# A change to a kernel

A Trainium2 kernel in Tile. Each change is traced through the code before it is run; then its result is given, and at the end why.

## The inputs

From the reference program:

~~~python
kernel_name = 'mk_adaln_d2_jaxref_r8_9ab8e8'
~~~

The reference program's inputs, by name, type and shape:

~~~text
L0_attn_x: float32 [2, 512, 512]
L0_attn_wq: float32 [512, 512]
L0_attn_wk: float32 [512, 128]
L0_attn_wv: float32 [512, 128]
L0_attn_wo: float32 [512, 512]
L0_ffn_A_w: float32 [512, 512]
L0_ffn_B_w: float32 [512, 512]
L0_ffn_Wq_w: float32 [16, 512]
L0_ffn_keys: float32 [64, 16]
L0_c: float32 [2, 512]
L0_wmod: float32 [512, 3072]
L1_attn_codes_attn: int32 [4, 512, 512]
L1_attn_scales_attn: float32 [4, 512, 8]
L1_attn_codes_gu: int32 [2, 1792, 512]
L1_attn_scales_gu: float32 [2, 1792, 8]
L1_attn_codes_down: int32 [512, 1792]
L1_attn_scales_down: float32 [512, 28]
L1_attn_lora_A_h: float32 [6, 16, 512]
L1_attn_lora_A_down: float32 [16, 1792]
L1_attn_lora_B_attn: float32 [4, 512, 16]
L1_attn_lora_B_gu: float32 [2, 1792, 16]
L1_attn_lora_B_down: float32 [512, 16]
L1_ffn_gate_q: int32 [1792, 512]
L1_ffn_gate_absmax: float32 [14336]
L1_ffn_up_q: int32 [1792, 512]
L1_ffn_up_absmax: float32 [14336]
L1_ffn_down_q: int32 [512, 1792]
L1_ffn_down_absmax: float32 [14336]
L1_c: float32 [2, 512]
L1_wmod: float32 [512, 3072]
~~~

## The kernel

This version passes the check below. Parts that the changes do not touch are left out, as marked.

~~~python
from contextlib import ExitStack
import numpy as np
import concourse.bass as bass
import concourse.tile as tile
from concourse import mybir
from concourse.masks import make_identity
from concourse._compat import with_exitstack
F32 = mybir.dt.float32
F32R = mybir.dt.float32r
BF16 = mybir.dt.bfloat16
I32 = mybir.dt.int32
AF = mybir.ActivationFunctionType
ALU = mybir.AluOpType
AX = mybir.AxisListType
PSUM = bass.MemoryType.PSUM
P = 128
D = 512
S = 512
KC = D // P
NB = 2
M = 1792
MC = M // P
# ... lines 23 to 32 stand in the diff
AHEAD = 3
H_V = True
CHAINS = {
    "T": [
        ("T", 0.11966442316770554, -0.7024359107017517),
        ("A", 1.0, -0.35479098558425903),
# ... lines 39 to 60 left out
        ("K", 0.011478287167847157, 0.06810200959444046),
    ],
}
FUNCS = {"S": AF.Sin, "T": AF.Tanh, "A": AF.Abs}
@with_exitstack
def adaln_kernel(ctx: ExitStack, tc: tile.TileContext, io: dict, out: bass.AP):
# ... lines 67 to 93 stand in the diff
    mask_h = cst.tile([P, 2, P], BF16, name="mask_h")
    nc.gpsimd.memset(idhalf, 0.0)
    nc.gpsimd.memset(mask_h, 0.0)
    for gg in range(2):
        for r in range(2):
# ... lines 99 to 107 stand in the diff
    for n, c in CHAINS.items():
# ... lines 109 to 119 stand in the diff
        if vector:
            nc.vector.tensor_copy(hi, src)
# ... lines 122 to 131 stand in the diff
                next(gen)
            except StopIteration as e:
                return e.value
    def run(*gens):
        gens = list(gens)
        while gens:
            for g_ in list(gens):
                if next(g_, StopIteration) is StopIteration:
                    gens.remove(g_)
    def some(gen, n):
        for _ in range(n):
# ... lines 143 to 188 stand in the diff
        nc.vector.scalar_tensor_tensor(mag, mag, 0.25, pf, ALU.max, ALU.max)
        nc.vector.tensor_scalar(gf, pf, 0.0, 2.0, ALU.is_ge, ALU.mult)
        nc.vector.scalar_tensor_tensor(gf, gf, -1.0, mag, ALU.add, ALU.mult)
        yield
        gts = []
        for b in range(NB):
            pg = bank(f"pg{name}{b}", tag)
            for k in range(KC):
                matmul(pg[:, k * P : (k + 1) * P], gf[:, k, b : b + 1].to_broadcast([P, P]), ident, start=True, stop=True)
            gt = xp.tile([P, D], F32, tag=f"gate{g}{b}", name=f"gate{name}{b}")
            nc.scalar.copy(gt, pg)
# ... lines 200 to 206 stand in the diff
            nc.vector.bn_stats(st[:, t, :], xt[4 * b + t])
            nc.vector.bn_aggr(mv[:, t, :], st[:, t, :])
        rs = wk.tile([P, 4], F32, tag="rs", name=f"rs{tag}{b}")
        nc.gpsimd.tensor_scalar(rs, mv[:, :, 1], 1e-5, None, ALU.add)
        nc.gpsimd.tensor_tensor(rs, rs, nhalf.to_broadcast([P, 4]), ALU.pow)
        xns, hh, hl = [], [], []
        for t in range(4):
# ... lines 214 to 228 stand in the diff
    nres = [0]
    def residual(t, pd, gate):
        nres[0] += 1
        tmp = page("e", f"rt{nres[0]}")
# ... lines 233 to 239 stand in the diff
                nc.scalar.activation(v, src, FUNCS[o[0]], bias=cbias[chain][:, i : i + 1], scale=o[1])
            elif o[0] == "U":
                nc.vector.tensor_scalar(v, src, o[1], None, ALU.max)
            else:
                nc.vector.tensor_scalar(v, src, o[1], o[2], ALU.max, ALU.add)
            src = v
            if i % 2:
                yield
# ... lines 248 to 280 stand in the diff
            ab = pool.tile([P, 2, D], F32, tag="lab", name=f"lab{n}", bufs=1)
            at, bt = ab[0:n, 0, :], ab[0:n, 1, :]
            nc.sync.dma_start(at, a)
# ... lines 284 to 298 stand in the diff
        nc.vector.tensor_scalar_mul(lb, lb, 1.0 / 3.0)
        for hf in range(2):
            wah, wal = [pool.tile([P, KC, 256], F32R, tag=f"wa{o}", name=f"wa{o}{hf}") for o in range(2)]
            for j in range(3):
                c_t = load_codes(io["codes_qkv"][j, hf], f"a{j}{hf}")
                v = yield from table(c_t, f"a{j}{hf}", "T")
                v3 = v.rearrange("p (c w) -> p c w", c=16)
                nc.vector.scalar_tensor_tensor(v3, v3, -1.0, sn[:, hf, j, :].unsqueeze(2).to_broadcast([P, 16, 64]), ALU.max, ALU.mult)
# ... lines 307 to 313 stand in the diff
                        vv = v[:, mm * D : (mm + 1) * D]
                        nc.vector.tensor_tensor(vv, vv, pl, ALU.add)
                else:
                    nc.gpsimd.tensor_tensor(wsum, wsum, v, ALU.add)
# ... lines 318 to 383 stand in the diff
        for gg in range(2):
# ... lines 385 to 396 stand in the diff
            mx = ap_.tile([P, 2, 4, 4], F32, tag="mx", name=f"mx{s}")
            for t in range(4):
                nk = (t + 1) * P
                per = 512 // nk
                for h0 in range(0, 4, per):
                    p1 = pair(f"p1{s}{t}{h0}")
                    pv1 = p1[:, :, 0 : per * nk].rearrange("p g (j n) -> p g j n", j=per)
                    for r in range(2):
                        for gg in range(2):
                            rows = slice(64 * gg, 64 * gg + 64)
                            pinned(pv1[:, gg, :, nk - P : nk], idhalf[rows, r, :], mask_h[rows, r, :].unsqueeze(1).to_broadcast([64, per, P]), start=(r == 0), stop=False, skip_group_check=True)
                    for j in range(per):
                        for gg in range(2):
# ... lines 410 to 560 stand in the diff
        qr = page("c", f"qr{b}")[0:16, :]
        nc.scalar.copy(qr, pr[0:16, :])
        psr = bank(f"psr{b}")
        for t in range(4):
            nc.tensor.matmul(psr[:, 64 * t : 64 * t + 64], qr[:, t * P : (t + 1) * P], keysT, start=True, stop=True)
        sc_ = fp.tile([P, 4, 64], F32, tag="rsc", name=f"rsc{b}")
        nc.scalar.copy(sc_, psr[:, 0:256].rearrange("p (t e) -> p t e", t=4))
        s2 = fp.tile([P, 4, 64], F32, tag="rs2", name=f"rs2{b}")
# ... lines 569 to 589 left out
        for t in range(4):
            pz = bank(f"pz{b}{t}")
            for k in range(KC):
                mm3(pz, hh[k][:, t * P : (t + 1) * P], hl[k][:, t * P : (t + 1) * P], wa[0][:, k, :], wa[1][:, k, :], k == 0, k == KC - 1)
            zg = page("c", f"zg{b}{t}")
            nc.vector.tensor_tensor(zg.rearrange("p (e r) -> p e r", r=8), pz.rearrange("p (e r) -> p e r", r=8), gt[:, t, :].unsqueeze(2).to_broadcast([P, 64, 8]), ALU.mult)
            yield
            pt = bank(f"pzt{b}{t}")
            for k in range(KC):
                nc.tensor.transpose(pt[:, k * P : (k + 1) * P], zg[:, k * P : (k + 1) * P], ident)
# ... lines 600 to 606 stand in the diff
            yield
    def stacked3(src, rows, n, low, pool, name):
        r = pool.tile([rows, n], F32R, name=name)
        lo = slice(32 * low, 32 * low + rows - 64)
        for o in range(0, n, D):
            f = page("c", f"f{name}{o}")[0:rows, 0 : min(D, n - o)]
            rr = r[:, o : min(n, o + D)]
            nc.sync.dma_start(f, src[:, o : min(n, o + D)])
# ... lines 615 to 618 left out
    order = []
    for tag in "af":
        for j0, j1 in PARTS:
            order += [(tag, "g", j) for j in range(j0, j1)] + [(tag, "d", jj) for jj in range(j0 // 2, j1 // 2)]
    made = {}
    def make(u):
        tag, kind, j = u
        name = f"{kind}{tag}{j}"
# ... lines 627 to 633 stand in the diff
        w = wtile(f"w{name}").rearrange("p k n -> p (k n)")
        wh, wl = w[:, 0:1024], w[:, 1024:2048]
        split(v, wh, wl, GU_V)
        return wh, wl
    def weights(u, ahead=None):
        n = order.index(u) + (AHEAD if ahead is None else ahead)
        while len(made) <= min(n, len(order) - 1):
            made[order[len(made)]] = make(order[len(made)])
# ... lines 642 to 648 stand in the diff
            for k in range(KC):
                mm3(po, mt[0][:, k, i * P : (i + 1) * P], mt[1][:, k, i * P : (i + 1) * P], hh[k], hl[k], k == 0, k == KC - 1)
            pos.append(po)
            yield
        for k in range(KC):
# ... lines 654 to 660 stand in the diff
            residual(4 * b + t, px, ga1[b])
            yield
        pu = bank(f"pu{b}")
        for k in range(KC):
            mm3(pu[0:96, :], agu[0][:, k, :], agu[1][:, k, :], hh[k], hl[k], k == 0, k == KC - 1)
        u3 = lp.tile([96, S], F32R, name=f"u3{b}")
# ... lines 667 to 681 stand in the diff
    finish(attention(1))
    weights(order[0])
    def swiglu(tag, xs, gate_of, hm, done=None):
        for j0, j1 in PARTS:
            hs = {}
            for j in range(j0, j1):
                wh, wl = weights((tag, "g", j))
                for b in range(NB):
# ... lines 690 to 701 left out
                    hh = hm.tile([P, S], F32R, tag="hmh", name=f"hmh{tag}{j}{b}", bufs=NH)
                    hl = hm.tile([P, S], F32R, tag="hml", name=f"hml{tag}{j}{b}", bufs=NH)
# ... lines 704 to 706 left out
            for jj in range(j0 // 2, j1 // 2):
                w = weights((tag, "d", jj))
                for i in range(2):
                    wd[2 * jj + i] = w[0][:, i * D : (i + 1) * D], w[1][:, i * D : (i + 1) * D]
            for b in range(NB):
                for t in range(4):
                    pd = bank(f"pd{tag}{j0}{b}{t}")
                    for j in range(j0, j1):
                        mm3(pd, hs[j, b][0][:, t * P : (t + 1) * P], hs[j, b][1][:, t * P : (t + 1) * P], wd[j][0], wd[j][1], j == j0, j == j1 - 1)
# ... lines 716 to 730 stand in the diff
def lay_out(inputs):
    g = {k: np.asarray(v) for k, v in inputs.items()}
    a = {}
    a["x"] = g["L0_attn_x"].reshape(NB * S, D)
    for l in range(2):
        a[f"L{l}_c"] = g[f"L{l}_c"].T.reshape(KC, P, 2).transpose(1, 0, 2)
        a[f"L{l}_wmod"] = g[f"L{l}_wmod"]
    for n in ("wq", "wk", "wv", "wo"):
# ... lines 739 to 782 left out
def kernel(**inputs):
# ... lines 784 to 786 left out
    arrays, io = {}, {}
    for name, a in lay_out(inputs).items():
        arrays[f"in_{name}"] = a
        io[name] = nc.dram_tensor(f"in_{name}", a.shape, mybir.dt.from_np(a.dtype), kind="ExternalInput").ap()
# ... lines 791 to 795 left out
~~~

## The check

Each version is built for the chip and then run in the instruction-level simulator with its race detector on. The run must end, and the outputs must be finite and agree with the reference within bounds. A version can fail by a data race, a semaphore race, a deadlock, NaN or inf, wrong values, a read of memory that it has not written, or a refusal by the build. The simulator fills memory that was never written with NaN and refuses most reads of bytes that still belong to an earlier tile. Tile gives a tile its slot at its first write; tiles of one tag take their slots in the order in which the code first writes them, while other ready work may be reordered; a deadlock over slots is found when the kernel is built.

## Change 1, to the kernel above

~~~diff
--- before.py
+++ after.py
@@ -23,10 +23,9 @@
 NEG = -3.0e38
 PAGES = {"a": 4, "b": 2, "c": 2, "e": 2}
 NH = 7
-NE = 8
+NE = 6
 NS = 3
-NR = 11
-LAG = 3
+LAG = 2
 LEAD = 16
 FIRST = 4
 GU_V = False
@@ -67,27 +66,49 @@
     nc = tc.nc
     cst = ctx.enter_context(tc.tile_pool(name="cst", bufs=1))
     xp = ctx.enter_context(tc.tile_pool(name="xp", bufs=1))
-    w8 = ctx.enter_context(tc.tile_pool(name="w8", bufs=6))
     wk = ctx.enter_context(tc.tile_pool(name="wk", bufs=2))
-    mtp = ctx.enter_context(ExitStack())
+    hp = ctx.enter_context(tc.tile_pool(name="hp", bufs=1))
+    w8 = ctx.enter_context(tc.tile_pool(name="w8", bufs=1))
+    dqa = ctx.enter_context(tc.tile_pool(name="dqa", bufs=1))
     dr = ctx.enter_context(tc.tile_pool(name="dr", bufs=2, space=bass.MemoryType.DRAM))
+    mid = ctx.enter_context(ExitStack())
+    mg = mid.enter_context(tc.tile_pool(name="mg", bufs=1, side="right"))
     latt = ctx.enter_context(ExitStack())
     psp = [latt.enter_context(tc.tile_pool(name="ps", bufs=1, space=PSUM))]
-    PAIRS = {"pp": 3, "av": 1}
-    BANKS = {"pp": 6, "av": 2}
-    def pair(name, tag="pp"):
-        return psp[0].tile([P, 2, 512], F32, tag=tag, name=name, bufs=PAIRS[tag])
+    BANKS = {"pp": 6, "w": 2}
+    def pair(name):
+        return psp[0].tile([P, 2, 512], F32, tag="pp", name=name, bufs=3)
     def bank(name, tag="pp"):
-        if len(psp) == 1:
-            return pair(name, tag)[:, 0, :]
-        return psp[1].tile([P, 512], F32, tag="s" + tag, name=name, bufs=BANKS[tag])
+        if len(psp) == 2:
+            return psp[1].tile([P, 512], F32, tag="s" + tag, name=name, bufs=BANKS[tag])
+        if tag == "pp":
+            return pair(name)[:, 0, :]
+        return psp[0].tile([P, 512], F32, tag=tag, name=name, bufs=1)
     apool = [None, "page_a", PAGES["a"]]
     def page(tag, name):
         if tag == "a":
             return apool[0].tile([P, D], F32, tag=apool[1], name=name, bufs=apool[2])
         return wk.tile([P, D], F32, tag=f"page_{tag}", name=name, bufs=PAGES[tag])
-    def wtile(name):
-        return w8.tile([P, KC, D], F32R, tag="w8", name=name)
+    def hpage(name):
+        return hp.tile([P, S], F32R, tag="h", name=name, bufs=16)
+    class Ring:
+        def __init__(self, shape, dtype, tag, n, pool):
+            self.shape, self.dtype, self.tag = shape, dtype, tag
+            self.parts, self.at = [(pool, n)], 0
+        def more(self, pool, n):
+            self.parts.append((pool, n))
+            self.at = 0
+        def __call__(self, name):
+            i = self.at % sum(n for _, n in self.parts)
+            self.at += 1
+            for j, (pool, n) in enumerate(self.parts):
+                if i < n:
+                    return pool.tile(self.shape, self.dtype, tag=f"{self.tag}{j}", name=name, bufs=n)
+                i -= n
+    wtile = Ring([P, KC, D], F32R, "w8", 4, w8)
+    vtile = Ring([P, 1024], F32, "v", 2, dqa)
+    ctile = Ring([P, 1024], I32, "codes", 1, dqa)
+    stile = Ring([P, 1024], F32, "scl", 1, dqa)
     ident = cst.tile([P, P], F32, name="ident")
     make_identity(nc, ident)
     idhalf = cst.tile([P, 2, P], BF16, name="idhalf")
@@ -99,9 +120,6 @@
             rows = slice(64 * gg, 64 * gg + 64)
             nc.gpsimd.affine_select(idhalf[rows, r, :], idhalf[rows, r, :], pattern=[[-1, P]], compare_op=ALU.not_equal, fill=1.0, base=64 * r, channel_multiplier=1)
             nc.gpsimd.affine_select(mask_h[rows, r, :], mask_h[rows, r, :], pattern=[[-1, P]], compare_op=ALU.is_ge, fill=NEG, base=64 * r, channel_multiplier=1)
-    sel = cst.tile([P, 2], F32, name="sel")
-    for b in range(2):
-        nc.vector.tensor_reduce(sel[:, b : b + 1], ident.rearrange("p (j r) -> p r j", r=32)[:, b : b + 1, :], AX.X, ALU.add)
     nhalf = cst.tile([P, 1], F32, name="nhalf")
     nc.gpsimd.memset(nhalf, -0.5)
     cbias = {n: cst.tile([P, len(c)], F32, name=f"cbias{n}") for n, c in CHAINS.items()}
@@ -109,11 +127,6 @@
         for i, o in enumerate(c):
             if o[0] in FUNCS:
                 nc.gpsimd.memset(cbias[n][:, i : i + 1], o[2])
-    xt = []
-    for t in range(8):
-        x_t = xp.tile([P, D], F32, name=f"x{t}")
-        nc.sync.dma_start(x_t, io["x"][t * P : (t + 1) * P, :])
-        xt.append(x_t)
     identr = cst.tile([P, P], F32R, name="identr")
     nc.vector.tensor_copy(identr, ident)
     def split(src, hi, lo, vector=False):
@@ -122,10 +135,19 @@
         else:
             nc.scalar.copy(hi, src)
         nc.vector.tensor_tensor(lo, src, hi, ALU.subtract)
-    def mm3(dst, ah, al, bh, bl, start=True, stop=True):
-        nc.tensor.matmul(dst, ah, bh, start=start, stop=False)
-        nc.tensor.matmul(dst, ah, bl, start=False, stop=False)
-        nc.tensor.matmul(dst, al, bh, start=False, stop=stop)
+    def mm3(dst, ah, al, bh, bl, start=True, stop=True, matmul=nc.tensor.matmul):
+        matmul(dst, ah, bh, start=start, stop=False)
+        matmul(dst, ah, bl, start=False, stop=False)
+        matmul(dst, al, bh, start=False, stop=stop)
+    chain = [None]
+    def pin(m):
+        if chain[0] is not None:
+            tc.add_manual_dep(m.ins, chain[0].name, mybir.DependencyInfo(mybir.DependencyClass.NoSync, mybir.DependencyReason.DATA), reason="order of the two passes and of what is made beside")
+        chain[0] = m.ins
+    def pinned(*args, **kw):
+        pin(nc.tensor.matmul(*args, **kw))
+    def pinned_transpose(*args):
+        pin(nc.tensor.transpose(*args))
     def finish(gen):
         while True:
             try:
@@ -143,46 +165,41 @@
             if next(gen, StopIteration) is StopIteration:
                 return
             yield
-    def mods_start(layer):
-        ct = wk.tile([P, KC, 2], F32, name=f"ct{layer}", bufs=1)
-        nc.sync.dma_start(ct, io[f"L{layer}_c"])
-        sc = wk.tile([P, KC, 32], F32, name=f"sc{layer}", bufs=1)
-        nc.gpsimd.memset(sc, 0.0)
-        nc.scalar.activation(sc[:, :, 0:2], ct, AF.Silu)
-        return sc
-    parts = [(0, 0), (0, 1), (0, 2), (0, 3), (0, 4), (0, 5), (1, 0), (1, 1), (1, 3), (1, 4)]
+    sct = []
+    def mods_start():
+        for layer in range(2):
+            ct = wk.tile([P, KC, 2], F32, name=f"ct{layer}", bufs=1)
+            nc.sync.dma_start(ct, io[f"L{layer}_c"])
+            sct.append(ct)
+    parts = [(l, n, c) for l, n in ((0, 2), (0, 3), (0, 4), (0, 5), (1, 0), (1, 1), (1, 2), (1, 3), (1, 4), (1, 5)) for c in range(KC)]
     loaded, wmp = [], []
+    def wm_of(layer, n, c, w):
+        return io[f"L{layer}_wmod"].rearrange("(k p) n -> p k n", p=P)[:, :, n * D + c * P : n * D + c * P + w]
     def load_mod():
         if parts:
-            layer, n = parts.pop(0)
-            halves = []
-            for i in range(2):
-                wm = wmp[-1].tile([P, 2, D], F32, tag="wm", name=f"wm{layer}_{n}{i}", bufs=2)
-                nc.sync.dma_start(wm, io[f"L{layer}_wmod"].rearrange("(k p) n -> p k n", p=P)[:, 2 * i : 2 * i + 2, n * D : (n + 1) * D])
-                halves.append(wm)
-            loaded.append(halves)
-    def mod(name, sc, matmul, tag):
-        wm = loaded.pop(0)
-        pm = bank(f"pm{name}", tag)
-        for k in range(KC):
-            matmul(pm[32 * k : 32 * k + 32, :], sc[:, k, :], wm[k // 2][:, k % 2, :], start=True, stop=True, tile_position=(0, 32 * k))
-        load_mod()
-        strip = page("e", f"strip{name}")
-        nc.scalar.copy(strip, pm)
-        yield
+            layer, n, c = parts.pop(0)
+            wm = wmp[-1].tile([P, KC, P], F32, tag="wm", name=f"wm{layer}_{n}{c}", bufs=2)
+            nc.sync.dma_start(wm, wm_of(layer, n, c, P))
+            loaded.append(wm)
+    def mod(layer, name, matmul, tag):
         pf = bank(f"pf{name}", tag)
-        for k in range(KC):
-            matmul(pf[:, 2 * k : 2 * k + 2], strip[:, k * P : (k + 1) * P], sel, start=True, stop=True)
+        for c in range(KC):
+            wm = loaded.pop(0)
+            for k in range(KC):
+                matmul(pf[:, 2 * c : 2 * c + 2], wm[:, k, :], sct[layer][:, k, :], start=(k == 0), stop=(k == KC - 1))
+            load_mod()
+            if c < KC - 1:
+                yield
         return pf[:, 0 : 2 * KC].rearrange("p (k b) -> p k b", k=KC)
-    def mods_ss(name, sc, matmul=nc.tensor.matmul, tag="pp"):
+    def mods_ss(layer, name, matmul=nc.tensor.matmul, tag="w"):
         ss = cst.tile([P, 2, KC, 2], F32, name=f"ss{name}")
         for i in range(2):
-            pf = yield from mod(f"{name}{i}", sc, matmul, tag)
+            pf = yield from mod(layer, f"{name}{i}", matmul, tag)
             nc.vector.tensor_scalar_add(ss[:, i], pf, float(i))
             yield
         return ss
-    def mods_gate(name, g, sc, matmul=nc.tensor.matmul, tag="pp"):
-        pf = yield from mod(name, sc, matmul, tag)
+    def mods_gate(layer, name, g, matmul=nc.tensor.matmul, tag="w"):
+        pf = yield from mod(layer, name, matmul, tag)
         mag = cst.tile([P, KC, 2], F32, name=f"mag{name}")
         gf = cst.tile([P, KC, 2], F32, name=f"gf{name}")
         nc.vector.tensor_scalar(mag, pf, -1.0, None, ALU.mult)
@@ -200,7 +217,7 @@
             gts.append(gt)
             yield
         return gts
-    def layernorm_T(b, ss, tag, alloc):
+    def layernorm_T(b, ss, tag, transpose=nc.tensor.transpose, bk="pp"):
         st = wk.tile([P, 4, 6], F32, tag="st", name=f"st{tag}{b}")
         mv = wk.tile([P, 4, 2], F32, tag="mv", name=f"mv{tag}{b}")
         for t in range(4):
@@ -214,15 +231,15 @@
             xn = page("a", f"xn{tag}{b}{t}")
             nc.vector.tensor_scalar(xn, xt[4 * b + t], mv[:, t, 0:1], rs[:, t : t + 1], ALU.subtract, ALU.mult)
             xns.append(xn)
-            yield
+        yield
         for k in range(KC):
-            pt = bank(f"pt{tag}{b}{k}")
+            pt = bank(f"pt{tag}{b}{k}", bk)
             for t in range(4):
-                nc.tensor.transpose(pt[:, t * P : (t + 1) * P], xns[t][:, k * P : (k + 1) * P], ident)
+                transpose(pt[:, t * P : (t + 1) * P], xns[t][:, k * P : (k + 1) * P], ident)
             hk = page("b", f"hk{tag}{b}{k}")
             nc.scalar.activation(hk, pt, AF.Identity, bias=ss[:, 0, k, b : b + 1], scale=ss[:, 1, k, b : b + 1])
-            hh.append(alloc(f"hh{tag}{b}{k}"))
-            hl.append(alloc(f"hl{tag}{b}{k}"))
+            hh.append(hpage(f"hh{tag}{b}{k}"))
+            hl.append(hpage(f"hl{tag}{b}{k}"))
             split(hk, hh[k], hl[k])
             yield
         return hh, hl
@@ -233,7 +250,7 @@
         nc.vector.tensor_tensor(tmp, pd, gate, ALU.mult)
         nc.gpsimd.tensor_tensor(xt[t], xt[t], tmp, ALU.add)
     def table(codes, name, chain):
-        v = dq.tile([P, 1024], F32, tag="v", name=f"v{name}", bufs=3)
+        v = vtile(f"v{name}")
         src = codes
         for i, o in enumerate(CHAINS[chain]):
             if o[0] in FUNCS:
@@ -248,33 +265,41 @@
         nc.vector.scalar_tensor_tensor(v, codes, 7.0, v, ALU.subtract, ALU.mult)
         return v
     def load_codes(codes_ap, name):
-        c_t = dq.tile([P, 1024], I32, tag="codes", name=f"c{name}", bufs=2)
+        c_t = ctile(f"c{name}")
         nc.sync.dma_start(c_t, codes_ap)
         return c_t
     def dequant(codes_ap, scales_ap, name, chain):
         c_t = load_codes(codes_ap, name)
-        s_t = dq.tile([P, 1024], F32, tag="scl", name=f"s{name}", bufs=2)
+        s_t = stile(f"s{name}")
         for r in range(2):
             nc.sync.dma_start(s_t[64 * r : 64 * r + 64, :], scales_ap[r : r + 1, :].to_broadcast([64, 1024]))
         v = yield from table(c_t, name, chain)
         nc.vector.scalar_tensor_tensor(v, v, -1.0, s_t, ALU.max, ALU.mult)
         return v
-    def load_w(name, n, dst=None):
+    def load_w(name, n, dst=None, stage=None):
         src = io[name].rearrange("(k p) n -> p k n", p=P)
         if n == D:
-            wh, wl = wtile(f"wh_{name}"), wtile(f"wl_{name}")
-            for k in range(KC):
-                f = page("c", f"w_{name}{k}")
-                nc.sync.dma_start(f, src[:, k, :])
-                split(f, wh[:, k, :], wl[:, k, :])
+            wh, wl = dst or (wtile(f"wh_{name}"), wtile(f"wl_{name}"))
+            for i in range(2):
+                if stage:
+                    f2 = stage(f"w_{name}{i}")
+                    nc.sync.dma_start(f2, src[:, 2 * i : 2 * i + 2, :])
+                for j in range(2):
+                    k = 2 * i + j
+                    if stage:
+                        f = f2[:, j, :]
+                    else:
+                        f = page("c", f"w_{name}{k}")
+                        nc.sync.dma_start(f, src[:, k, :])
+                    split(f, wh[:, k, :], wl[:, k, :])
         else:
             wh, wl = dst
             f = page("c", f"w_{name}")[:, 0 : KC * n].rearrange("p (k n) -> p k n", k=KC)
             nc.sync.dma_start(f, src)
             split(f, wh, wl)
         return wh, wl
-    def merged(mt, pool):
-        sn = cst.tile([P, 2, 3, 16], F32, name="sn")
+    def merged(pool):
+        sn = pool.tile([P, 2, 3, 16], F32, name="sn")
         nc.sync.dma_start(sn, io["scales_qkv"])
         nc.vector.tensor_scalar_mul(sn, sn, 1.0 / 3.0)
         def lora(n, a, b):
@@ -284,15 +309,17 @@
             nc.sync.dma_start(bt, b)
             return at, bt
         a3, b3 = lora(16, io["A_o"], io["B_oT"])
-        woh, wol = wtile("woh"), wtile("wol")
+        woh = wol = None
         for hf in range(2):
             v = yield from dequant(io["codes_o"][hf], io["scales_o"][hf], f"o{hf}", "T")
             for mm in range(2):
                 mcc = 2 * hf + mm
-                pl = bank(f"plo{mcc}", "av")
+                pl = bank(f"plo{mcc}", "w")
                 nc.tensor.matmul(pl, a3[:, mcc * P : (mcc + 1) * P], b3, start=True, stop=True)
                 vv = v[:, mm * D : (mm + 1) * D]
                 nc.vector.tensor_tensor(vv, vv, pl, ALU.add)
+                if woh is None:
+                    woh, wol = wtile("woh"), wtile("wol")
                 split(vv, woh[:, mcc, :], wol[:, mcc, :])
                 yield
         la, lb = lora(48, io["A_qkv"], io["B_qkvT"])
@@ -307,7 +334,7 @@
                 if j == 0:
                     wsum = v
                     for mm in range(2):
-                        pl = bank(f"pl{hf}{mm}", "av")
+                        pl = bank(f"pl{hf}{mm}", "w")
                         for i in range(2):
                             mcc = 2 * mm + i
                             nc.tensor.matmul(pl[:, 256 * i : 256 * i + 256], lb[:, mcc * P : (mcc + 1) * P], la[:, 256 * hf : 256 * hf + 256], start=True, stop=True)
@@ -318,66 +345,89 @@
                 yield
             split(wsum.rearrange("p (m i) -> p m i", m=4), wah, wal)
             yield
+            while not mt:
+                yield
             for ii in range(2):
                 i = 2 * hf + ii
-                pm_ = bank(f"pmt{i}", "av")
+                pm_ = bank(f"pmt{i}", "w")
                 for m in range(KC):
                     mm3(pm_, wah[:, m, ii * P : (ii + 1) * P], wal[:, m, ii * P : (ii + 1) * P], woh[:, m, :], wol[:, m, :], m == 0, m == KC - 1)
                     if m == 0:
                         nc.tensor.matmul(pm_[:, i * P : (i + 1) * P], identr, identr, start=False, stop=False, skip_group_check=True)
                 split(pm_, mt[0][:, i, :], mt[1][:, i, :])
                 yield
-    lrp = latt.enter_context(tc.tile_pool(name="l0r", bufs=1))
-    l0p = latt.enter_context(tc.tile_pool(name="l0p", bufs=1))
+    mt = []
+    l0p = latt.enter_context(tc.tile_pool(name="l0p", bufs=1, side="right"))
+    ap_ = latt.enter_context(tc.tile_pool(name="at", bufs=2, side="right"))
     apool[0] = l0p
-    def rpage(name):
-        return lrp.tile([P, S], F32R, tag="r", name=name, bufs=NR)
+    wmp.append(l0p)
+    def etile(name):
+        return ap_.tile([P, 2, 512], F32, tag="E", name=name, bufs=NE)
+    mods_start()
+    xt = []
+    def load_x(b):
+        for t in range(4 * b, 4 * b + 4):
+            x_t = xp.tile([P, D], F32, name=f"x{t}")
+            nc.sync.dma_start(x_t, io["x"][t * P : (t + 1) * P, :])
+            xt.append(x_t)
+    load_x(0)
+    for n in range(2):
+        for i in range(2):
+            wm = etile(f"wm0_{n}{i}").rearrange("p a (k c) -> p (a k) c", k=2)
+            nc.sync.dma_start(wm, wm_of(0, n, 2 * i, 2 * P))
+            loaded += [wm[:, :, 0:P], wm[:, :, P : 2 * P]]
+    for ct in sct:
+        nc.scalar.activation(ct, ct, AF.Silu)
+    kv = wtile("kv").rearrange("p k (i n) -> p i k n", i=4)
+    wkv = etile("wkv").rearrange("p a (k c) -> p a k c", k=KC)
+    for i, name in enumerate(("wk", "wv")):
+        nc.sync.dma_start(wkv[:, i], io[name].rearrange("(k p) n -> p k n", p=P))
+        split(wkv[:, i], kv[:, 2 * i], kv[:, 2 * i + 1])
+    wkk, wvv = (kv[:, 0], kv[:, 1]), (kv[:, 2], kv[:, 3])
+    wq = load_w("wq", D, stage=etile)
+    load_x(1)
+    for _ in range(2):
+        load_mod()
     KSs, QSs = [], []
     for i in range(NS):
         KS = l0p.tile([P, S], F32R, name=f"KS{i}")
         nc.gpsimd.memset(KS.bitcast(F32), 1.0)
         KSs.append(KS)
+        QSs.append(ap_.tile([P, 4, S], F32R, name=f"QS{i}", bufs=1))
     Vs, kds, qds = [], [], {}
-    sc0 = mods_start(0)
-    wmp.append(l0p)
-    load_mod()
-    ssa = finish(mods_ss("0a", sc0))
-    kv = wtile("kv").rearrange("p k (i n) -> p i k n", i=4)
-    wkk = load_w("wk", P, (kv[:, 0], kv[:, 1]))
-    wq = load_w("wq", D)
-    wvv = load_w("wv", P, (kv[:, 2], kv[:, 3]))
-    def inputs_of(b):
-        hh, hl = finish(layernorm_T(b, ssa, "a", rpage))
+    def inputs_of(b, matmul, transpose, bk):
+        hh, hl = yield from layernorm_T(b, ssa, "a", transpose, bk)
         def project(w, c, name):
-            pq = bank(f"p{name}")
+            pq = bank(f"p{name}", bk)
             for k in range(KC):
-                mm3(pq, w[0][:, k, c * P : (c + 1) * P], w[1][:, k, c * P : (c + 1) * P], hh[k], hl[k], k == 0, k == KC - 1)
+                mm3(pq, w[0][:, k, c * P : (c + 1) * P], w[1][:, k, c * P : (c + 1) * P], hh[k], hl[k], k == 0, k == KC - 1, matmul)
+                yield
             return pq
         def stacked(pq, name, scale, order):
             f = page("c", f"f{name}")
             nc.scalar.activation(f, pq, AF.Copy, scale=scale)
-            hl_ = rpage(f"h{name}"), rpage(f"l{name}")
+            hl_ = hpage(f"h{name}"), hpage(f"l{name}")
             split(f, *hl_)
             d = dr.tile([P, 3, S], F32, name=f"d{name}", bufs=1)
             for i, o in enumerate(order):
                 nc.sync.dma_start(d[:, i, :], hl_[o].bitcast(F32))
             return d
-        kds.append(stacked(project(wkk, 0, f"k{b}"), f"k{b}", 1.0, (0, 1, 0)))
-        for c in range(KC):
-            qds[b, c] = stacked(project(wq, c, f"q{b}{c}"), f"q{b}{c}", 0.25, (0, 0, 1))
-        pv = project(wvv, 0, f"v{b}")
+        kds.append(stacked((yield from project(wkk, 0, f"k{b}")), f"k{b}", 1.0, (0, 1, 0)))
+        qds[b, 0] = stacked((yield from project(wq, 0, f"q{b}0")), f"q{b}0", 0.25, (0, 0, 1))
+        pv = yield from project(wvv, 0, f"v{b}")
         vf = page("c", f"vf{b}")
         nc.scalar.copy(vf, pv)
-        pvt = bank(f"pvt{b}")
-        for t in range(4):
-            nc.tensor.transpose(pvt[:, t * P : (t + 1) * P], vf[:, t * P : (t + 1) * P], ident)
-        V = l0p.tile([P, 4, 8, 16, 2], F32, name=f"V{b}")
-        nc.gpsimd.memset(V, 1.0)
-        nc.vector.tensor_copy(V[:, :, :, :, 0], pvt.rearrange("p (t g d) -> p t g d", t=4, g=8))
-        Vs.append(V)
-    ap_ = latt.enter_context(tc.tile_pool(name="at", bufs=2))
-    for i in range(NS):
-        QSs.append(ap_.tile([P, 4, S], F32R, name=f"QS{i}", bufs=1))
+        for c in range(1, KC):
+            qds[b, c] = stacked((yield from project(wq, c, f"q{b}{c}")), f"q{b}{c}", 0.25, (0, 0, 1))
+            if c == 1:
+                pvt = bank(f"pvt{b}", bk)
+                for t in range(4):
+                    transpose(pvt[:, t * P : (t + 1) * P], vf[:, t * P : (t + 1) * P], ident)
+                V = l0p.tile([P, 4, 8, 16, 2], F32, name=f"V{b}")
+                nc.gpsimd.memset(V, 1.0)
+                nc.vector.tensor_copy(V[:, :, :, :, 0], pvt.rearrange("p (t g d) -> p t g d", t=4, g=8))
+                Vs.append(V)
+                yield
     steps = [(b, c) for b in range(NB) for c in range(KC)]
     def load_step(s):
         b, c = steps[s]
@@ -385,12 +435,6 @@
             q = qds[b, c].rearrange("(h g d) s t -> g (d s) h t", g=2, d=16)[gg]
             nc.gpsimd.dma_start(QSs[s % NS][64 * gg : 64 * gg + 48, :, :], q)
             nc.gpsimd.dma_start(KSs[s % NS][64 * gg : 64 * gg + 48, :], kds[b][32 * c + 16 * gg : 32 * c + 16 * gg + 16].rearrange("d s t -> (d s) t"))
-    chain = [None]
-    def pinned(*args, **kw):
-        m = nc.tensor.matmul(*args, **kw)
-        if chain[0] is not None:
-            tc.add_manual_dep(m.ins, chain[0].name, mybir.DependencyInfo(mybir.DependencyClass.NoSync, mybir.DependencyReason.DATA), reason="order of the two passes")
-        chain[0] = m.ins
     def pass1():
         for s in range(8):
             KS, QS = KSs[s % NS], QSs[s % NS]
@@ -410,151 +454,151 @@
                             rows = slice(64 * gg, 64 * gg + 48)
                             pinned(pv1[:, gg, j, :], QS[rows, h0 + j, t * P : (t + 1) * P], KS[rows, 0:nk], start=False, stop=(j == per - 1), skip_group_check=True)
                     nc.vector.tensor_reduce(mx[:, :, h0 : h0 + per, t], pv1, AX.X, ALU.max)
+                    if (t, h0 + per) == (3, 4):
+                        pmx = pair(f"pmx{s}")[:, 0, :]
+                        pinned_transpose(pmx[0:32, 0:P], mx.rearrange("p g h t -> p (g h t)"), ident)
+                        mr = ap_.tile([32, P], F32R, tag="mr", name=f"mr{s}")
+                        nc.scalar.activation(mr, pmx[0:32, 0:P], AF.Copy, scale=-1.0)
+                        for g in range(2):
+                            nc.gpsimd.dma_start(QS[64 * g + 48 : 64 * g + 49, :, :], mr[16 * g : 16 * g + 16, :])
                     yield s
-            pmx = bank(f"pmx{s}")
-            nc.tensor.transpose(pmx[0:32, 0:P], mx.rearrange("p g h t -> p (g h t)"), ident)
-            mr = ap_.tile([32, P], F32R, tag="mr", name=f"mr{s}")
-            nc.scalar.activation(mr, pmx[0:32, 0:P], AF.Copy, scale=-1.0)
-            for gg in range(2):
-                nc.gpsimd.dma_start(QS[64 * gg + 48 : 64 * gg + 49, :, :], mr[16 * gg : 16 * gg + 16, :])
     os_ = {}
-    late = []
-    def scores(s, num, dd):
-        b, c = steps[s]
-        KS, QS = KSs[s % NS], QSs[s % NS]
-        pav = pair(f"pav{s}", "av")
-        for kb in range(4):
-            q0 = kb * P
-            nq = S - q0
-            per = 512 // nq
-            es = {}
-            for h0 in range(0, 4, per):
-                p2 = pair(f"p2{s}{kb}{h0}")
-                for gg in range(2):
-                    rows = slice(64 * gg, 64 * gg + 49)
-                    pinned(p2[:, gg, 0 : per * nq].rearrange("p (j n) -> p j n", j=per), KS[rows, q0 : q0 + P], QS[rows, h0 : h0 + per, q0:S], start=True, stop=True)
-                E = ap_.tile([P, 2, 512], F32, tag="E", name=f"E{s}{kb}{h0}", bufs=NE)
-                nc.scalar.activation(E[:, :, 0 : per * nq], p2[:, :, 0 : per * nq], AF.Exp)
-                dg = E[:, :, 0 : per * nq] if per == 1 else E.rearrange("p g (j n) -> p (g j) n", j=per)
-                dg = dg[:, :, 0:P]
-                nc.gpsimd.affine_select(dg, dg, pattern=[[0, 2 * per], [1, P]], compare_op=ALU.is_ge, fill=0.0, base=0, channel_multiplier=-1)
-                for gg in range(2):
-                    for j in range(per):
-                        es[gg, h0 + j] = E[:, gg, j * nq : (j + 1) * nq]
-                yield
-            def values(es=es, kb=kb, q0=q0):
-                for gg in range(2):
-                    for j in range(4):
-                        pinned(pav[32 * j : 32 * j + 32, gg, q0:S], Vs[b][:, kb, 2 * c + gg].rearrange("p d x -> p (d x)"), es[gg, j], start=(kb == 0), stop=(kb == 3), tile_position=(0, 32 * j), skip_group_check=True)
-            late.append((LAG, values))
-        def copy():
-            for gg in range(2):
-                av = page("b", f"av{s}{gg}")
-                nc.scalar.copy(av, pav[:, gg, :])
-                nc.sync.dma_start(dd[4 * gg : 4 * gg + 4, :], av.rearrange("(j r) t -> r j t", r=32)[1])
-                nc.sync.dma_start(num[64 * gg : 64 * gg + 64, :], av.rearrange("(p x) t -> x p t", x=2)[0])
-        late.append((LAG, copy))
+    ready = []
     def pass2():
         for s in range(8):
             b, c = steps[s]
+            KS, QS = KSs[s % NS], QSs[s % NS]
             num = page("a", f"num{s}")
             dd = dr.tile([8, S], F32, tag="dd", name=f"dd{s}")
-            yield from scores(s, num, dd)
-            def norm(s=s, b=b, c=c, num=num, dd=dd):
-                rec = page("a", f"rec{s}")
-                cd = ap_.tile([P, 32], F32, tag="cd", name=f"cd{s}")
-                nc.sync.dma_start(cd, dd.rearrange("h (a n) -> (h a) n", n=32))
-                nc.vector.reciprocal(cd, cd)
-                rd = dr.tile([8, S], F32, tag="rd", name=f"rd{s}")
-                nc.sync.dma_start(rd.rearrange("h (a n) -> (h a) n", n=32), cd)
-                for h in range(8):
-                    nc.sync.dma_start(rec[16 * h : 16 * h + 16, :], rd[h : h + 1, :].to_broadcast([16, S]))
-                nc.vector.tensor_tensor(num, num, rec, ALU.mult)
-                oh = rpage(f"oh{s}")
-                ol = rpage(f"ol{s}")
-                split(num, oh, ol)
-                os_[b, c] = oh, ol
-            late.append((LAG, norm))
-    def out_proj(b, t, pw, ks):
-        for k in ks:
-            oh, ol = os_[b, k]
-            ts = slice(t * P, (t + 1) * P)
-            for lo, hi in ((oh, wo[0]), (oh, wo[1]), (ol, wo[0])):
-                pinned(pw, lo[:, ts], hi[:, k, :], start=(k == 0 and hi is wo[0] and lo is oh), stop=(k == KC - 1 and lo is ol))
-        if KC - 1 in ks:
+            for qb in range(4):
+                if qb % 2 == 0:
+                    pav = psp[0].tile([P, 2, 2, P], F32, tag="av", name=f"pav{s}{qb}", bufs=1)
+                for kb in range(qb + 1):
+                    p2 = pair(f"p2{s}{qb}{kb}")
+                    for gg in range(2):
+                        rows = slice(64 * gg, 64 * gg + 49)
+                        pinned(p2[:, gg, :].rearrange("p (j n) -> p j n", j=4), KS[rows, kb * P : (kb + 1) * P], QS[rows, :, qb * P : (qb + 1) * P], start=True, stop=True)
+                    E = etile(f"E{s}{qb}{kb}")
+                    nc.scalar.activation(E, p2, AF.Exp)
+                    if kb == qb:
+                        dg = E.rearrange("p g (j n) -> p (g j) n", j=4)
+                        nc.gpsimd.affine_select(dg, dg, pattern=[[0, 8], [1, P]], compare_op=ALU.is_ge, fill=0.0, base=0, channel_multiplier=-1)
+                    def values(E=E, s=s, qb=qb, kb=kb, pav=pav, num=num, dd=dd):
+                        b, c = steps[s]
+                        for gg in range(2):
+                            for j in range(4):
+                                first_of = kb == 0 and qb % 2 == 0 and gg == 0
+                                pinned(pav[32 * j : 32 * j + 32, gg, qb % 2, :], Vs[b][:, kb, 2 * c + gg].rearrange("p d x -> p (d x)"), E[:, gg, j * P : (j + 1) * P], start=first_of, stop=(kb == qb), tile_position=(0, 32 * j), skip_group_check=True)
+                        if kb == qb and qb % 2:
+                            q0 = (qb - 1) * P
+                            av = page("b", f"av{s}{qb}").rearrange("p (g n) -> p g n", g=2)
+                            nc.scalar.copy(av, pav.rearrange("p g a n -> p g (a n)"))
+                            nc.sync.dma_start(dd.rearrange("(g j) t -> j g t", g=2)[:, :, q0 : q0 + 2 * P], av.rearrange("(j r) g t -> r j g t", r=32)[1])
+                            for gg in range(2):
+                                nc.sync.dma_start(num[64 * gg : 64 * gg + 64, q0 : q0 + 2 * P], av.rearrange("(p x) g t -> x p g t", x=2)[0][:, gg, :])
+                    ready.append(values)
+                    yield
+            ready.append((s, num, dd))
+    def norm(s, num, dd):
+        b, c = steps[s]
+        rec = page("a", f"rec{s}")
+        cd = ap_.tile([P, 32], F32, tag="cd", name=f"cd{s}")
+        nc.sync.dma_start(cd, dd.rearrange("h (a n) -> (h a) n", n=32))
+        nc.vector.reciprocal(cd, cd)
+        rd = dr.tile([8, S], F32, tag="rd", name=f"rd{s}")
+        nc.sync.dma_start(rd.rearrange("h (a n) -> (h a) n", n=32), cd)
+        for h in range(8):
+            nc.sync.dma_start(rec[16 * h : 16 * h + 16, :], rd[h : h + 1, :].to_broadcast([16, S]))
+        nc.vector.tensor_tensor(num, num, rec, ALU.mult)
+        oh = hpage(f"oh{s}")
+        ol = hpage(f"ol{s}")
+        split(num, oh, ol)
+        os_[b, c] = oh, ol
+    def out_proj(b, t, pw, k):
+        oh, ol = os_[b, k]
+        ts = slice(t * P, (t + 1) * P)
+        mm3(pw, oh[:, ts], ol[:, ts], wo[0][:, k, :], wo[1][:, k, :], k == 0, k == KC - 1, pinned)
+        if k == KC - 1:
             residual(4 * b + t, pw, ga0[b])
     def beside():
-        ga0.extend((yield from mods_gate("0a", 0, sc0, pinned)))
-        ssb.append((yield from mods_ss("0f", sc0, pinned)))
-        gb0.extend((yield from mods_gate("0f", 1, sc0, pinned)))
-        ss1a.append((yield from mods_ss("1a", sc1, pinned)))
+        yield from inputs_of(1, pinned, pinned_transpose, "w")
+        wo.extend(load_w("wo", D))
+        ga0.extend((yield from mods_gate(0, "0a", 0, pinned)))
+        ssb.append((yield from mods_ss(0, "0f", pinned)))
+        gb0.extend((yield from mods_gate(0, "0f", 1, pinned)))
         while (0, 3) not in os_:
             yield
         yield
         for t in range(4):
-            out_proj(0, t, bank(f"pw0{t}"), range(KC))
-            yield
-        ss1b.append((yield from mods_ss("1f", sc1, pinned)))
-    ga0, gb0, ssb, ss1a, ss1b = [], [], [], [], []
-    inputs_of(0)
+            pw = bank(f"pw0{t}", "w")
+            for k in range(KC):
+                out_proj(0, t, pw, k)
+                yield
+        f0.append((yield from layernorm_T(0, ssb[0], "f", pinned_transpose, "w")))
+    wo, ga0, gb0, ssb, f0 = [], [], [], [], []
+    ssa = finish(mods_ss(0, "0a", tag="pp"))
+    finish(inputs_of(0, nc.tensor.matmul, nc.tensor.transpose, "pp"))
     load_step(0)
     load_step(1)
-    first = pass1()
-    for i in range(11):
+    first, others = pass1(), beside()
+    for _ in range(6):
+        next(others)
+    for i in range(LEAD):
         next(first)
-    inputs_of(1)
-    wo = load_w("wo", D)
-    sc1 = mods_start(1)
-    for i in range(LEAD - 11):
-        next(first, None)
-    others = beside()
-    queue = []
+        next(others)
+        next(others)
+    merge = merged(mg)
     n = 0
     for _ in pass2():
-        for d, f in late:
-            queue.append((n + d, f))
-        late.clear()
-        while queue and queue[0][0] <= n:
-            queue.pop(0)[1]()
         next(first, None)
-        s, i = divmod(n, 11)
+        if n % 10 == 0:
+            next(first, None)
+            if n < 60:
+                load_step(n // 10 + 2)
+        next(others, None)
+        if n % 2 and n > 8:
+            next(merge)
         n += 1
-        if i == 0 and s < 6:
-            load_step(s + 2)
-        if i % 3 == 1:
-            next(others, None)
-    queue = [f for d, f in queue + late]
-    for f in queue[:-1]:
-        f()
+        if n % 2 == 0:
+            while len([f for f in ready if callable(f)]) > LAG:
+                f = ready.pop(0)
+                f() if callable(f) else norm(*f)
+            while ready and not callable(ready[0]):
+                norm(*ready.pop(0))
+    while callable(ready[0]):
+        ready.pop(0)()
     p0, p1 = pair("pw10"), pair("pw12")
     pws = [p0[:, 0, :], p0[:, 1, :], p1[:, 0, :], p1[:, 1, :]]
     for t in range(4):
-        out_proj(1, t, pws[t], range(KC - 1))
+        for k in range(KC - 1):
+            out_proj(1, t, pws[t], k)
     finish(others)
-    queue[-1]()
+    norm(*ready.pop(0))
     for t in range(4):
-        out_proj(1, t, pws[t], (KC - 1,))
-    ssb, ss1a, ss1b = ssb[0], ss1a[0], ss1b[0]
+        out_proj(1, t, pws[t], KC - 1)
+    ssb = ssb[0]
     latt.close()
     psp.append(ctx.enter_context(tc.tile_pool(name="ps1", bufs=1, space=PSUM, reuse_waits="tile")))
-    dq = ctx.enter_context(tc.tile_pool(name="dq", bufs=2, reuse_waits="tile"))
-    hp = ctx.enter_context(tc.tile_pool(name="hp", bufs=1, side="right", reuse_waits="tile"))
-    def hpage(name):
-        return hp.tile([P, S], F32R, tag="h", name=name, bufs=16)
-    mtpool = mtp.enter_context(tc.tile_pool(name="mt", bufs=1, side="right", reuse_waits="tile"))
-    mt = [mtpool.tile([P, KC, D], F32R, name=n) for n in ("mth", "mtl")]
-    hkp = mtp.enter_context(tc.tile_pool(name="hkeep", bufs=1, side="right", reuse_waits="tile"))
+    mtpool = mid.enter_context(tc.tile_pool(name="mt", bufs=1, side="right", reuse_waits="tile"))
+    mt += [mtpool.tile([P, KC, D], F32R, name=n) for n in ("mth", "mtl")]
+    hkp = mid.enter_context(tc.tile_pool(name="hkeep", bufs=1, side="right", reuse_waits="tile"))
     apool[0] = hkp
-    lff = ctx.enter_context(ExitStack())
+    wmp.append(hkp)
+    for _ in range(2 - len(loaded)):
+        load_mod()
+    lff = mid.enter_context(ExitStack())
     fp = lff.enter_context(tc.tile_pool(name="ff", bufs=1, side="right", reuse_waits="tile"))
-    merge = merged(mt, fp)
-    wa, wb = load_w("A_wT", D), load_w("B_wT", D)
+    wa = load_w("A_wT", D)
+    wb = load_w("B_wT", D, dst=[fp.tile([P, KC, D], F32R, name=f"wb{i}") for i in range(2)])
     wr = [fp.tile([P, KC, 16], F32R, name=f"wr{i}") for i in range(2)]
     load_w("Wq_wT", 16, wr)
     keysT = fp.tile([16, 64], F32, name="keysT")
     nc.sync.dma_start(keysT, io["keysT"])
     def experts(b):
-        hh, hl = yield from layernorm_T(b, ssb, "f", hpage)
+        if b == 0:
+            hh, hl = f0[0]
+        else:
+            hh, hl = yield from layernorm_T(b, ssb, "f")
         pr = bank(f"pr{b}")
         for k in range(KC):
             mm3(pr[0:16, :], wr[0][:, k, :], wr[1][:, k, :], hh[k], hl[k], k == 0, k == KC - 1)
@@ -600,7 +644,7 @@
             zh, zl = [fp.tile([P, KC, P], F32R, tag=f"z{i}", name=f"z{i}{b}{t}", bufs=2) for i in range(2)]
             split(pt.rearrange("p (k n) -> p k n", k=KC), zh, zl)
             yield
-            pb = bank(f"pb{b}{t}")
+            pb = bank(f"pb{b}{t}", "w")
             for k in range(KC):
                 mm3(pb, zh[:, k, :], zl[:, k, :], wb[0][:, k, :], wb[1][:, k, :], k == 0, k == KC - 1)
             residual(4 * b + t, pb, gb0[b])
@@ -627,7 +671,7 @@
         v = finish(dequant(io[f"codes_{tag}{kind}"][j], io[f"scales_{tag}{kind}"][j], name, "T" if len(made) <= FIRST else "S"))
         if tag == "a" and kind == "d":
             for i2 in range(2):
-                pl = bank(f"pl{name}{i2}", "av")
+                pl = bank(f"pl{name}{i2}", "w")
                 nc.tensor.matmul(pl, lora["ad"][:, (2 * j + i2) * P : (2 * j + i2 + 1) * P], lora["bd"], start=True, stop=True)
                 vv = v[:, 512 * i2 : 512 * i2 + 512]
                 nc.vector.tensor_tensor(vv, vv, pl, ALU.add)
@@ -642,7 +686,7 @@
         return made[u]
     xs, ga1 = [], []
     def attention(b):
-        hh, hl = yield from layernorm_T(b, ss1a, "c", hpage)
+        hh, hl = yield from layernorm_T(b, ss1a, "c")
         pos = []
         for i in range(KC):
             po = bank(f"po{b}{i}")
@@ -654,7 +698,7 @@
             split(pos[k], hh[k], hl[k])
             yield
         for t in range(4):
-            px = bank(f"px{b}{t}", "av")
+            px = bank(f"px{b}{t}", "w")
             for k in range(KC):
                 for j, hx in enumerate((hh, hl)):
                     nc.tensor.matmul(px[:, k * P : (k + 1) * P], hx[k][:, t * P : (t + 1) * P], identr, start=(j == 0), stop=(j == 1), skip_group_check=True)
@@ -667,15 +711,20 @@
         nc.scalar.copy(u3, pu[0:96, :])
         nc.vector.tensor_tensor(u3[32:64, :], pu[32:64, :], u3[32:64, :], ALU.subtract)
         xs.append((hh, hl, u3))
-    run(experts(0), some(merge, 12), some(merge, 12))
-    run(experts(1), merge, merge)
+    def mods_1():
+        ss1a.append((yield from mods_ss(1, "1a")))
+        ga1.extend((yield from mods_gate(1, "1a", 0)))
+        ss1b.append((yield from mods_ss(1, "1f")))
+        gb1.extend((yield from mods_gate(1, "1f", 1)))
+    ss1a, ss1b, gb1 = [], [], []
+    later = mods_1()
+    run(experts(0), some(merge, 16), some(later, 8))
+    run(experts(1), merge)
     lff.close()
+    finish(later)
+    ss1a, ss1b = ss1a[0], ss1b[0]
     lp = ctx.enter_context(tc.tile_pool(name="lp", bufs=1, reuse_waits="tile"))
     lora = {"bgu": stacked3(io["B_gu3"], 96, 2 * M, 2, lp, "bgu")}
-    wmp.append(hkp)
-    parts.extend([(1, 2), (1, 5)])
-    load_mod()
-    ga1.extend(finish(mods_gate("1a", 0, sc1, tag="av")))
     agu = [hkp.tile([P, KC, 96], F32R, name=f"agu{i}") for i in range(2)]
     load_w("A_gu3T", 96, agu)
     finish(attention(0))
@@ -716,15 +765,20 @@
                     residual(4 * b + t, pd, gate_of[b])
                     if done and j1 == MC:
                         done(4 * b + t)
-    gb1 = finish(mods_gate("1f", 1, sc1, tag="av"))
-    mtp.close()
+    mid.close()
+    w8b = ctx.enter_context(tc.tile_pool(name="w8b", bufs=1, reuse_waits="tile"))
+    wtile.more(w8b, 2)
+    dqb = ctx.enter_context(tc.tile_pool(name="dqb", bufs=1, reuse_waits="tile"))
+    vtile.more(dqb, 1)
+    ctile.more(dqb, 1)
+    stile.more(dqb, 1)
     lp2 = ctx.enter_context(tc.tile_pool(name="lp2", bufs=1, reuse_waits="tile"))
     lora["ad"] = stacked3(io["A_down3"], 80, M, 1, lp2, "ad")
     lora["bd"] = stacked3(io["B_down3"], 80, D, 2, lp2, "bd")
     hm = ctx.enter_context(tc.tile_pool(name="hm", bufs=1, side="right", reuse_waits="tile"))
     apool[:] = hm, "hmh", NH
     swiglu("a", xs, ga1, hm)
-    xs = [finish(layernorm_T(b, ss1b, "d", hpage)) for b in range(NB)]
+    xs = [finish(layernorm_T(b, ss1b, "d")) for b in range(NB)]
     def store(t):
         nc.sync.dma_start(out[t * P : (t + 1) * P, :], xt[t])
     swiglu("f", xs, gb1, hm, store)
~~~

### Trace

1. The diff, hunk by hunk.
- Constants: `NE = 6`, `LAG = 2`, `NR` removed. `PAGES["a"]` stays 4.
- Pools: `hp`, `w8`, `dqa` go left; `mg`, `l0p`, `at` go right. PSUM tags are `pp` (3 pairs), `w` (1 bank) and `av` (1 bank). `Ring` now hands out `wtile`, `vtile`, `ctile` and `stile`.
- `mm3` takes a `matmul`; `pin` chains matmuls and transposes.
- Modulation: `wm` tiles are [P, KC, P], and `mod` accumulates directly in `pf`.
- `layernorm_T` writes four `xn` pages of tag `a`, then yields once, then transposes.
- `merged` starts during attention. `load_w` stages in E tiles.
- `pass1` pins the max transpose. `pass2` walks `qb, kb`, with `ready` closures and `norm`.
- `beside` adds `inputs_of(1)`, `out_proj` for batch 0, and layernorm `f` of batch 0.
- After `latt.close()`: `mt`, `hkeep`, `ff`, `mods_1`, and later pools that grow the rings.

2. PSUM space. `pp` has 3 × 2 = 6 banks, `w` has 1, and `av` is 2·2·128·4 = 2048 B, so 1 bank. The total is 8. After the close, 6 + 2 = 8. This fits.

3. Are the flags in `pav` right? `first_of` is set for `kb == 0`, even `qb`, `gg == 0`, once for each of the four quadrants. The Trainium skill's PSUM page says `first_mm` clears the bank's bits on the quadrants written, and a matmul without it overwrites where a bit is clear. `gg = 1` and odd `qb` at `kb = 0` then overwrite disjoint columns, and later `kb` add. `start=first_of` is right. In `mod`, each column group ends before the next `start`, so clearing bits costs nothing.

4. SBUF during attention, in bytes.
- Left: cst about 2720, xp 24576, wk about 12672, hp 32768, w8 32768, dqa 16384, in all 121888.
- Right: mg 384 + 4096 + 8192 = 12672; l0p 8192 (page a) + 4096 (wm) + 6144 (KS) + 8192 (V) = 26624; at 24576 (QS) + 24576 (E) + 1536 = 50688, in all 89984.
- The sum is 211872 against about 208 KiB. It fits by about 1 KiB. Padding and the left-out lines keep this from being exact.

5. E tiles. Set-up writes 4 (`wm0_*`), 1 (`wkv`) and 2 (`w_wq*`), which is 7 against 6 slots. The seventh waits until one of the six is freed; the first, for one, is read in `mods_ss(0, "0a")` and needs only `sct`. In pass 2, at most 2 leftovers plus 2 new tiles await `values`, so 4 of 6 are held.

6. `wtile`, 4 slots: kv, two for wq, two for wo, then woh and wol. The fifth waits on kv and the next two on wq, all last read in `inputs_of(1)`. `merge` starts at n = 9, after 38 + 10 steps of `others`, so those reads are earlier in the code. `w` has one bank, and merge's `pl` can fall between writes of `pw`. Its matmul is not pinned, so the pinned chain proceeds past it and `pw` is released.

7. Tag `a` of `l0p` has 4 slots. Users in pass 2 are `num{s}`, `rec{s}`, and now the four `xn` pages of `layernorm_T(0, ssb[0], "f", ...)` inside `beside`. Question: can the four `xn` fall while a `num` is live?
- `others` is stepped 6 + 2·16 = 38 times before pass 2. `inputs_of(1)` has 5 layernorm yields, 6 projections × 4, and one after V, which is 30. The gates and shifts add 6 + 8 + 6 = 20. The wait on `(0, 3) not in os_` is therefore reached by loop index about 12, long before it opens.
- Loop index i (n before increment) produces tile i + 1. Step s owns tiles 10s + 1 to 10s + 10. The record for s = 3 is appended at index 40. At index 41, n becomes 42 and `ready` is [v39, v40, norm3, v41, v42]. Two values run, then `norm(3)`.
- Index 42: the while loop ends and the bare `yield` is taken. Indices 43 to 58 are the 16 yields of `out_proj` for 4 t × 4 k. Index 59 enters `layernorm_T`, and all four `xn` are written before its first yield.

8. What is live at index 59?
- For s = 5, tile 53 is `(qb, kb) = (1, 1)`. Its `values` closure issues the first DMA into `num5`. At the end of index 57 only v57 and v58 remain, so `num5` already has its first write.
- The `(5, num, dd)` record is appended at index 60. At the end of index 61, `ready` is [v59, v60, norm5, v61, v62]; v59 and v60 run, then `norm(5)`, which writes `rec5`.
- `num4` and `rec4` ended with `norm(4)` at index 51.
- The first writes in tag `a`, in code order, are therefore num5, xn0, xn1, xn2, xn3, rec5.

9. Do four slots suffice? num5, xn0, xn1 and xn2 fill them, and xn3 needs one released. `num5` is released only after `nc.vector.tensor_tensor(num, num, rec, ALU.mult)` and the split, which need `rec5`. `rec5` comes after xn3 in the tag. The xn pages are read by `for t in range(4): transpose(..., xns[t][:, k * P ...])` for every k. The pinned transposes of k = 0 come in order, so t = 3 waits for xn3, and no xn is finished before k = 3. Hence xn3 waits on num5, num5 on rec5, and rec5 on xn3. Reordering other work cannot open this cycle.

10. Is the count sensitive? `num5` is live in code from about index 55 to 61, so a shift of two steps earlier keeps the overlap. The step into the wait has nearly 30 steps of slack. The yields of `out_proj` and the `norm(3)` index are exact from printed lines.

11. A second place is `loaded`. It holds 8 E-tile views plus 2 `wm`. Every pop calls `load_mod()`, so the length stays 10 through 8 + 16 pops. At `latt.close()`, ten layer 1 tiles of `l0p` are still unread, and `range(2 - len(loaded))` is empty. `mods_1` reads them after their pool is closed, the last two only after `mt` has been written over that region. That is either a refused use or another cycle over `sw` banks; it is met later than step 9.

12. Weighing. Steps 2 to 6 close. The page `a` cycle follows on every schedule from the tag's order and its count of four, and a slot deadlock is found at build. The closed-pool reads of step 11 are a further fault whose form is less certain. The forecast is a deadlock.

Verdict before the run: it deadlocks (chance of passing: 6 in 100).

### Result

The version deadlocked.

~~~text
DeadlockException: Deadlock detected!
Tile sga1_4668 (needed by I-4669, InstDMACopy from kernel.py::275) is waiting for a slot of tag 'scl0' of pool 'dqa' (bufs=1); all of that tag's slots are held by sga0_4645.
Tile w_A_wT2_3385 (needed by I-3386, InstDMACopy from kernel.py::293) is waiting for a slot of tag 'page_c' of pool 'wk' (bufs=2); all of that tag's slots are held by w_A_wT0_3377, w_A_wT1_3381.
Tile wm1_02_981 (needed by I-982, InstDMACopy from kernel.py::182) is waiting for a slot of tag 'wm' of pool 'l0p' (bufs=2); all of that tag's slots are held by wm1_00_940, wm1_01_959.
Tile wh_A_wT_3375 (needed by I-3379, InstTensorCopy from kernel.py::136) is waiting for a slot of tag 'w80' of pool 'w8' (bufs=4); all of that tag's slots are held by wh_wo_804, wl_wo_805, woh_1574, wol_1575.
Tile xnf03_2780 (needed by I-2781, InstTensorScalarPtr from kernel.py::232) is waiting for a slot of tag 'page_a' of pool 'l0p' (bufs=4); all of that tag's slots are held by num5_2444, xnf00_2774, xnf01_2776, xnf02_2778.
Tile cga0_4643 (needed by I-4644, InstDMACopy from kernel.py::269) is waiting for a slot of tag 'codes0' of pool 'dqa' (bufs=1); all of that tag's slots are held by ca21_3813.
Tile va21_3815 (needed by I-3816, InstActivation from kernel.py::257) is waiting for a slot of tag 'v0' of pool 'dqa' (bufs=2); all of that tag's slots are held by va01_3598, va11_3738.
If the tiles on a line above must be live at the same time, raise bufs= for their tag or give some of them another tag.
  line 846, in kernel: with tile.TileContext(nc) as tc:
~~~

## Trying a fix

Step 9 found this: xnf03 waits on page_a while num5, xnf00, xnf01 and xnf02 hold its four slots. Step 11 found the other root: wm1_02 waits behind wm1_00 and wm1_01, layer 1 tiles placed in l0p. Both are mended here.

~~~diff
--- before.py
+++ after.py
@@ -177,5 +177,5 @@
         return io[f"L{layer}_wmod"].rearrange("(k p) n -> p k n", p=P)[:, :, n * D + c * P : n * D + c * P + w]
     def load_mod():
-        if parts:
+        if parts and parts[0][0] < len(wmp):
             layer, n, c = parts.pop(0)
             wm = wmp[-1].tile([P, KC, P], F32, tag="wm", name=f"wm{layer}_{n}{c}", bufs=2)
@@ -218,5 +218,5 @@
             yield
         return gts
-    def layernorm_T(b, ss, tag, transpose=nc.tensor.transpose, bk="pp"):
+    def layernorm_T(b, ss, tag, transpose=nc.tensor.transpose, bk="pp", stage=None):
         st = wk.tile([P, 4, 6], F32, tag="st", name=f"st{tag}{b}")
         mv = wk.tile([P, 4, 2], F32, tag="mv", name=f"mv{tag}{b}")
@@ -229,5 +229,7 @@
         xns, hh, hl = [], [], []
         for t in range(4):
-            xn = page("a", f"xn{tag}{b}{t}")
+            if stage and t % 2 == 0:
+                x2 = stage(f"xn{tag}{b}{t}")
+            xn = x2[:, t % 2, :] if stage else page("a", f"xn{tag}{b}{t}")
             nc.vector.tensor_scalar(xn, xt[4 * b + t], mv[:, t, 0:1], rs[:, t : t + 1], ALU.subtract, ALU.mult)
             xns.append(xn)
@@ -535,5 +537,5 @@
                 out_proj(0, t, pw, k)
                 yield
-        f0.append((yield from layernorm_T(0, ssb[0], "f", pinned_transpose, "w")))
+        f0.append((yield from layernorm_T(0, ssb[0], "f", pinned_transpose, "w", etile)))
     wo, ga0, gb0, ssb, f0 = [], [], [], [], []
     ssa = finish(mods_ss(0, "0a", tag="pp"))
~~~

Two E tiles now hold the four normalised pages, so num5 and rec5 have page_a to themselves. At most four E tiles await values, which makes six of six: tight, but each wait points backwards in code. The guard loads all 16 layer 0 parts from l0p, leaves loaded empty at the close, and puts layer 1 in hkp. No space is added. The main risk is a later fault in left-out lines. Chance of passing: 66 in 100.

The patched version passed the check.

The patched version passed, not run on a chip; the two repairs were not run apart. It removes the page cycle and the backlog, giving up prefetch of layer 1 parts during attention and two spare E slots for a while. The forecast's "each wait points backwards in code" holds for the borrowed tiles, but need not for set-up: there the seventh E tile waits for any one of six, and the reads of the four `wm0_*` among them stand later in code, in `mods_ss`.

## Why change 1 failed

A tile waits at its first write until a slot of its tag is free, as the message says, so the tiles that fill a tag must not all need a later tile of it before they are freed. Before the change, layernorm `f` of batch 0 ran in `experts(0)`, after attention, when no `num` was live.

Tiles that overlap by offset keep their first writes in program order, so a prefetch left in a closed pool can hold up the pool placed over it. Before the change `loaded` ran one part ahead, and `(1, 2)` and `(1, 5)` were added only after `wmp.append(hkp)`. That the backlog was a cycle of its own is likely, not shown.

On a chip. The build stops while the instructions are being ordered, so no program exists and nothing reaches a chip.

The trace in hindsight. Steps 7 to 9 decided it, and their counts hold. Step 11's "it is met later than step 9" is left open by the report: the blocked write of `wm1_02` is I-982, ahead of I-2781 for `xnf03`, but the reads that it waits for stand after both, in `mods_1`. Both waits stand in one report, which shows neither which blocked first nor whether the `wm` wait is a cycle of its own. The report shows no "refused use", only slot waits. Its count of ten pending tiles is right, and its order for the last two holds in code: `some(later, 8)` makes eight pops, and `finish(later)` comes after `run(experts(1), merge)` has exhausted `merge`. In the patched version `loaded` is empty at `latt.close()`, so `range(2 - len(loaded))` now loads two parts into `hkp`. Step 4's total leans on left-out lines. Step 1 counts `out_proj` for batch 0 among what `beside` adds, but `beside` ran it before the change too.

To carry over. When work is interleaved into a loop, list the first writes of each shared page tag in code order and check that the tiles still held, with the new ones, leave a slot for any later tile of that tag that they need before they are freed. When a prefetch loads one per pop, compare the number pending at the hand-over with the tag's slots, and check which pool those tiles lie in.
